# A change to a kernel

A Trainium2 kernel in raw Bass. Each change is traced through the code before it is run; then its result is given, and at the end why.

## The inputs

From the reference program:

~~~python
kernel_name = 'mk_vit_tower_cls_d1_tok_img256_r4_2c8682'
~~~

The reference program's inputs, by name, type and shape:

~~~text
x: float32 [16, 64, 56, 56]
cls_tok: float32 [1, 1, 64]
L0_tok_W1: float32 [576, 64]
L0_tok_b1: float32 [64]
L0_tok_W2: float32 [64, 576]
L0_tok_b2: float32 [576]
L0_tok_W3: float32 [576, 64]
L0_tok_b3: float32 [64]
L0_attn_A_diag: float32 [64]
L0_attn_B: float32 [64, 64, 2]
L0_attn_C: float32 [64, 64, 2]
L0_attn_D: float32 [64]
L0_attn_dt: float32 [64]
L0_ffn_W_gat: float32 [64, 16]
L0_ffn_att_src: float32 [4, 4]
L0_ffn_att_dst: float32 [4, 4]
L0_ffn_b_gat: float32 [16]
L0_ffn_ln_gamma: float32 [16]
L0_ffn_ln_beta: float32 [16]
L0_ffn_W1: float32 [4, 64, 128]
L0_ffn_b1: float32 [4, 128]
L0_ffn_W2: float32 [4, 128, 64]
L0_ffn_b2: float32 [4, 64]
L0_ffn_edge_index: int32 [2, 262144]
~~~

## The kernel

This version passes the check below. Parts that the changes do not touch are left out, as marked.

~~~python
import concourse.bass as bass
from concourse import mybir
from contextlib import ExitStack
f32 = mybir.dt.float32
i32 = mybir.dt.int32
bf16 = mybir.dt.bfloat16
ALU = mybir.AluOpType
ACT = mybir.ActivationFunctionType
AX = mybir.AxisListType
IMAGES, CH, SIDE = 16, 64, 56
TOKENS = SIDE * SIDE
SEQ = TOKENS + 1
NODES = IMAGES * SEQ
ROWS = 8
CHUNK = ROWS * SIDE
CHUNKS = TOKENS // CHUNK
STEPS = CHUNK + 1
PAD = SIDE + 2
TAPS = 9
FOLD = 4
FP = CHUNK // FOLD
HEADS, EXPERTS = 4, 4
HE = HEADS * EXPERTS
HIDDEN = 128
TW = HE + 2 * HEADS
VW = HEADS + HE
RW = 2 * HEADS + HE
GRAPH_NODES = 16 * 1024
EDGES = 262144
P = 128
COLS = EDGES // P
HALF = COLS // 2
KEY_BASE = 0x30000000
NODE_SHIFT = 14
NODE_MASK = (1 << NODE_SHIFT) - 1
SAMPLE = 32
SAMPLES = COLS // SAMPLE
GRAPH_IMAGES = -(-GRAPH_NODES // SEQ)
EPS = 1e-5
DENOM_EPS = 1e-16
BIG = 1.0e30
TAP_PAIRS = 4
TILES = 2 * TAP_PAIRS + 1
LAST_TILE = TILES - 1
SLOTS = 3
SLOT_ROWS = ROWS + 2
def run(image, first=0, last=CHUNKS):
    return [(image, c) for c in range(first, last)]
LANES = [run(0) + run(1) + run(2, 2) +
# ... lines 50 to 52 left out
NSTEP = len(LANES[0])
GRAPH_STEPS = 19
EMPTY = 4
TURNS = list(range(GRAPH_STEPS)) + [None] * EMPTY + list(range(GRAPH_STEPS, NSTEP)) + [None] * 4
assert len(LANES[1]) == NSTEP and sorted(LANES[0] + LANES[1]) == [(n, c) for n in range(IMAGES) for c in range(CHUNKS)]
def stored_after(j):
    nodes = set(range(0, NODES, SEQ))
    for lane in LANES:
        for image, c in lane[:j + 1]:
            n0 = image * SEQ + 1 + c * CHUNK
            nodes.update(range(n0, n0 + CHUNK))
    return {k for k in range(GRAPH_NODES // P) if nodes.issuperset(range(k * P, (k + 1) * P))}
TILES_AFTER = [sorted(stored_after(j) - (stored_after(j - 1) if j else set())) for j in range(GRAPH_STEPS)]
assert sum(len(t) for t in TILES_AFTER) == P
def spans(tiles):
    out = []
    for k in tiles:
        if out and out[-1][1] == k:
            out[-1][1] = k + 1
        else:
            out.append([k, k + 1])
    return out
SC = 128
SIZES = [SC] * (COLS // SC - 1) + [112, 16]
SCHUNKS = len(SIZES)
FROM = [sum(SIZES[:k]) for k in range(SCHUNKS)]
assert sum(SIZES) == COLS
def gathered(k):
    return 16 * sum(SIZES[k % 2:k + 1:2])
NO_EDGES = EDGES + P
NT = 512
FF = NT // P
PAIR = 2 * NT
OUT_PAIRS = -(-(NODES - GRAPH_NODES) // PAIR)
GRAPH_PAIRS = GRAPH_NODES // PAIR
PAIRS = OUT_PAIRS + GRAPH_PAIRS
GK = 89
GATE_BATCHES = [GRAPH_NODES, GRAPH_NODES + P * GK, NODES - P * GK]
NODE_BATCHES = [(0, 24), (24, 56), (56, 88), (88, 112), (112, 128)]
NB = 32
BACK = 8
AHEAD = 3
SORT_AT = 4
SEARCH_AT = 12
BUSY_FROM = 4
BUSY_COLS = 256
BUSY = 22
BUSY_ROWS = 4
BETWEEN = [lambda p: 0, lambda p: 11, lambda p: 3 * p, lambda p: 3 * p]
FIRST_SEARCHED = 112
STARTS_AT = 26
ENDS_AT = 22
RAW_AT = 26
PSUM_FROM = GRAPH_STEPS + 4
EARLY_STEPS = 17
SCAN_AFTER_TURN = {31: 0, 37: 1, 43: 2, 49: 3, 54: 4, 59: 5, 63: 6}
SCAN_AFTER_PAIR = {4: 7, 14: 8, 24: 9, 35: 10, 44: 11}
GROUP = 4
def turn_source(phase, back):
    src = 0
    for n in range(phase):
        src = 1 - src ^ n % 2
    return 1 - src ^ phase % 2 if back else src
SORTED_IN = 1 - turn_source(6, 1)
def wait(eng, sem, value):
    if value > 0:
        eng.wait_ge(sem, value)
def build(nc, x, cls_tok, tokW1, tokb1, tokW2, tokb2, tokW3, tokb3, A_diag, Bmat, Cmat, Dvec, dtv,
          W_gat, att_src, att_dst, b_gat, ln_gamma, ln_beta, W1, b1, W2, b2, edges, out):
    keys_d = nc.dram_tensor("keys_d", [P * SAMPLES, SAMPLE], f32, kind="Internal").ap()
    starts_d = nc.dram_tensor("starts_d", [GRAPH_NODES + 1, 1], i32, kind="Internal").ap()
    adst_d = nc.dram_tensor("adst_d", [EDGES + P, HEADS], f32, kind="Internal").ap()
    table = nc.dram_tensor("table", [NODES, TW], f32, kind="Internal").ap()
    h_tok = nc.dram_tensor("h_tok", [NODES, CH], f32, kind="Internal").ap()
    xnT = nc.dram_tensor("xnT", [CH, NODES], f32, kind="Internal").ap()
    partial = nc.dram_tensor("partial", [NO_EDGES + 1, RW], f32, kind="Internal").ap()
    outputs_d = nc.dram_tensor("outputs_d", [2 * GRAPH_PAIRS * P, FF * EXPERTS * CH], f32, kind="Internal").ap()
    gates = nc.dram_tensor("gates", [NODES, EXPERTS], f32, kind="Internal").ap()
    ctx = ExitStack()
    with ctx:
        def sb(name, shape, dt=f32):
            return ctx.enter_context(nc.sbuf_tensor(name, shape, dt))
        def sem(name):
            return ctx.enter_context(nc.semaphore(name))
# ... lines 137 to 178 left out
        HW = HEADS * SC
# ... lines 180 to 207 left out
        SB = SAMPLES // 4
# ... lines 209 to 213 left out
        ARENA = 28056
        arena = sb("arena", [P, ARENA])
        at = [0]
        def carve(shape, dt=f32, pool=arena, limit=ARENA):
            n = 1
            for d in shape:
# ... lines 220 to 231 left out
        def early(shape, dt=f32):
            return carve(shape, dt, early_words, HE * SC)
# ... lines 234 to 295 left out
        GATED = len(gated_y)
        ps = ctx.enter_context(nc.psum_tensor("ps", [P, 8 * NT]))
        def bank(n, k=1):
            return ps[:, n * NT:(n + k) * NT]
# ... lines 300 to 312 left out
        S = {n: sem(n) for n in names}
# ... lines 314 to 316 left out
        raws = [S["raw0"], S["raw1"]]
        gath = [[S["gath00"], S["gath01"]], [S["gath10"], S["gath11"]]]
        search = [S["search0"], S["search1"]]
        scattered = [S["scattered0"], S["scattered1"]]
        res_st = [S["res_st0"], S["res_st1"]]
# ... lines 322 to 324 left out
        yst = [S["yst0"], S["yst1"]]
        nrows = [[S["nrow00"], S["nrow01"]], [S["nrow10"], S["nrow11"]]]
        yin = [S[f"yin{n}"] for n in range(BACK)]
        WEIGHT_LOADS = 44
        FRONT_OVER = 4
        HALVES = 2 * OUT_PAIRS
# ... lines 331 to 333 left out
        off = bass.IndirectOffsetOnAxis
        def node_count(n, half, upto):
            return 16 * sum(j // GROUP % 2 == half for a, b in NODE_BATCHES[n % 2:n + 1:2] for j in range(a, min(b, upto)))
        def x_loads(s):
            return 10 + sum(2 for z in range(2) if LANES[z][s][1] in (0, CHUNKS - 1))
        def x_count(s):
            return 16 * sum(x_loads(t) for t in range(s % SLOTS, s + 1, SLOTS))
        def own_count(j):
            return 16 * sum(len(spans(TILES_AFTER[t])) for t in range(j % 2, j + 1, 2))
        def stage(turn, lag):
            return TURNS[turn - lag] if turn >= lag else None
        def begun(turn):
            return sum(s is not None for s in TURNS[:max(turn, 0)])
        def node_of(j, z):
            image, c = LANES[z][j]
            return image * SEQ + 1 + c * CHUNK
        def lower_upper(z):
            return slice(z * CH, (z + 1) * CH)
        def r3(ap):
            return ap.rearrange("p (r q) -> p r q", q=SIDE)
        def slot(tile, s):
            return tile[:, s % SLOTS, :].rearrange("p (r q) -> p r q", q=PAD)
        def tap_view(s, t):
            z, i = t % 2, t // 2
            if t == LAST_TILE:
                return r3(xc[:, s % SLOTS, :])
            if i == TAP_PAIRS - 1:
                return r3(xd[z][:, s % SLOTS, :])
            return slot(xa[z], s)[:, i:i + ROWS, 0:SIDE]
        def gate_of(s, t):
            return bank(1 + t % 3)[:, 0:CHUNK] if s >= PSUM_FROM else gate[t % 3]
        def pair_node(k):
            return (GRAPH_NODES + k * PAIR if k < OUT_PAIRS - 1 else
                    NODES - PAIR if k == OUT_PAIRS - 1 else (k - OUT_PAIRS) * PAIR)
        block = ctx.enter_context(nc.Block())
        @block.sync
        def _(sp):
# ... lines 371 to 374 left out
            def w(dst, src):
                n[0] += 1
                sp.dma_start(dst, src, allow_slow_non_contiguous=True).then_inc(S["weights_in"], 16)
# ... lines 378 to 408 left out
            def load_rows(s):
                for z in range(2):
# ... lines 411 to 414 left out
                    src = x[image, :, r0:r1, :]
                    va, done, h = slot(xa[z], s), xin[s % SLOTS], lower_upper(z)
                    vd, vc = r3(xd[z][:, s % SLOTS, :]), r3(xc[:, s % SLOTS, :])
                    top, bottom = int(c == 0), int(c == CHUNKS - 1)
                    right = slice(1, SIDE)
                    d(va[0:CH, rows, 1:1 + SIDE], src).then_inc(done, 16)
                    d(va[CH:P, rows, 0:SIDE], src).then_inc(done, 16)
                    d(vd[0:CH, top:ROWS, 0:SIDE - 1], x[image, :, r0:ROWS * c + ROWS - 1, right]).then_inc(done, 16)
                    d(vd[CH:P, :, 0:SIDE - 1], x[image, :, ROWS * c:ROWS * c + ROWS, right]).then_inc(done, 16)
                    d(vc[h, 0:ROWS - bottom, 0:SIDE - 1], x[image, :, ROWS * c + 1:r1, right]).then_inc(done, 16)
                    if top:
                        d(va[:, 0, :], zrow[:, :]).then_inc(done, 16)
                        d(vd[0:CH, 0, :], zrow[0:CH, 0:SIDE]).then_inc(done, 16)
                    if bottom:
                        d(va[:, SLOT_ROWS - 1, :], zrow[:, :]).then_inc(done, 16)
                        d(vc[h, ROWS - 1, :], zrow[h, 0:SIDE]).then_inc(done, 16)
            sp.wait_ge(S["pads_zero"], 1)
            for s in range(SLOTS):
# ... lines 433 to 441 left out
            def store_step(j):
                q = j % 2
                sp.wait_ge(S["tmH_out"], j + 1)
                sp.wait_ge(S["tmX_out"], j + 1)
                for z in range(2):
                    rows = slice(node_of(j, z), node_of(j, z) + CHUNK)
                    d(table[rows, :].rearrange("(p j) w -> p j w", j=FOLD),
                      t_out[q][0:FP, :, z * TW:(z + 1) * TW]).then_inc(tm_st[q], 16)
                    d(h_tok[rows, :].rearrange("(p j) w -> p j w", j=FOLD),
                      h_out[q][0:FP, :, lower_upper(z)]).then_inc(tm_st[q], 16)
                    d(xnT[:, rows], xn[q][lower_upper(z), :]).then_inc(tm_st[q], 16)
            def search_moves(s):
                if s == SEARCH_AT:
                    sp.wait_ge(S["starts_ready"], 1)
                    d(starts_d[0:GRAPH_NODES, :].rearrange("(p k) w -> p (k w)", p=P), found_i)\
                        .then_inc(S["starts_st"], 16)
                    d(starts_d[GRAPH_NODES:GRAPH_NODES + 1, :], ends_i[0:1, 0:1]).then_inc(S["starts_st"], 16)
                    sp.wait_ge(S["starts_st"], 32)
                    d(ends_i[:, :].rearrange("p (m j) -> p m j", j=FF), starts_d[1:GRAPH_NODES + 1, :]
                      .rearrange("(m p j) w -> p m (j w)", p=P, j=FF)).then_inc(S["ends_in"], 16)
                    d(starts_i.rearrange("p (m j) -> p m j", j=FF), starts_d[0:GRAPH_NODES, :]
                      .rearrange("(m p j) w -> p m (j w)", p=P, j=FF)).then_inc(S["ends_in"], 16)
            def load_own(j):
                q = j % 2
                sp.wait_ge(tm_st[q], 96 * (j // 2 + 1))
                if j >= 2:
                    wait(sp, own_in[q], own_count(j - 2))
                for k0, k1 in spans(TILES_AFTER[j]):
                    d(own_a[:, k0:k1, :], table[k0 * P:k1 * P, HE + HEADS:TW].rearrange("(k p) w -> p k w", p=P))\
                        .then_inc(own_in[q], 16)
            def load_raw(k):
                cols = slice(FROM[k] * HEADS, (FROM[k] + SIZES[k]) * HEADS)
                d(raw[k % 2][:, 0:SIZES[k], :].rearrange("p a b -> p (a b)"), adst_v[:, cols]).then_inc(raws[k % 2], 16)
            def scan_moves(k):
                sp.wait_ge(S["scan_used"], k + 1)
                d(partial_v[:, FROM[k] * RW:(FROM[k] + SIZES[k]) * RW],
                  ring[k % 2][:, 0:SIZES[k], :].rearrange("p a b -> p (a b)")).then_inc(res_st[k % 2], 16)
                if k + 2 < SCHUNKS:
                    load_raw(k + 2)
            sp.wait_ge(S["cls_st"], 48)
            for turn, s in enumerate(TURNS):
# ... lines 483 to 486 left out
                if j is not None:
                    store_step(j)
                if j is not None and 0 < j < GRAPH_STEPS:
                    load_own(j - 1)
                if j == GRAPH_STEPS - 1:
                    load_own(j)
                    sp.sem_inc(S["rows_ready"], 1)
                if s is not None and s + SLOTS < NSTEP:
                    sp.wait_ge(S["prod_done"], TILES * (s + 1))
                    load_rows(s + SLOTS)
                search_moves(s)
                if s == RAW_AT:
                    for done in scattered:
                        sp.wait_ge(done, 16 * P // 2)
                    load_raw(0)
                    load_raw(1)
# ... lines 503 to 520 left out
            def load_x(k):
                for z in range(2):
                    n0 = pair_node(k) + z * NT
                    d(xf[k % 2][lower_upper(z), :], xnT[:, n0:n0 + NT]).then_inc(ffx[k % 2], 16)
            def load_h(k):
                n0 = pair_node(k)
                d(hr[k % 2], h_tok[n0:n0 + PAIR, :].rearrange("(z p j) c -> p z j c", z=2, j=FF)).then_inc(ff[k % 2], 16)
                if k < OUT_PAIRS:
                    d(gf[k % 2], gates[n0:n0 + PAIR, :].rearrange("(z p j) c -> p z j c", z=2, j=FF))\
                        .then_inc(ff[k % 2], 16)
            def store_out(k):
                n0 = pair_node(k)
                if k < OUT_PAIRS:
                    sp.wait_ge(S["yo_done"], 2 * k + 2)
                else:
                    sp.wait_ge(S["halves_out"], 2 * (k - OUT_PAIRS) + 2)
                d(out[n0:n0 + PAIR, :].rearrange("(z p j) c -> p z j c", z=2, j=FF), yo[k % 2]).then_inc(ost[k % 2], 16)
# ... lines 538 to 541 left out
            for k in range(PAIRS):
# ... lines 543 to 545 left out
                if k < OUT_PAIRS:
# ... lines 547 to 549 left out
                    if k + 2 < OUT_PAIRS + 2:
                        load_h(k + 2)
                else:
                    for z in range(2):
                        hidx = 2 * (k - OUT_PAIRS) + z
# ... lines 555 to 560 left out
            def load_y(hidx):
                d(yback[hidx % BACK], outputs_d[hidx * P:(hidx + 1) * P, :]).then_inc(yin[hidx % BACK], 16)
            for hidx in range(BACK):
                load_y(hidx)
            for k in range(max(SCAN_AFTER_PAIR.values()) + 1, SCHUNKS - 1):
                scan_moves(k)
            sp.wait_ge(res_st[1 - last_ring], 16 * len(SIZES[1 - last_ring::2]))
            d(own.rearrange("p (m j) w -> p m (j w)", j=FF), table[0:GRAPH_NODES, :]
              .rearrange("(m p j) w -> p m (j w)", p=P, j=FF)).then_inc(S["rows_in"], 16)
# ... lines 570 to 584 left out
        def _(pool):
# ... lines 586 to 593 left out
            g.memset(center[:, :], 0.0)
            for t in (w1s, w2s, w3s):
                g.memset(t[:, :], 0.0)
            g.memset(wproj2[:, :], 0.0)
            g.memset(eps_c[:, :], EPS)
            g.memset(none[:, :], 0.0)
            g.iota(iota_i, pattern=[[1, P]], base=0, channel_multiplier=0)
            g.iota(node_i, pattern=[[1, P]], base=0, channel_multiplier=P)
            g.iota(part_i[:, :], pattern=[[1, 1]], base=0, channel_multiplier=1)
            g.drain()
            g.memset(none[:, 0:HEADS], -BIG)
            g.drain()
            for z in range(2):
                h = lower_upper(z)
                g.memset(mean[h, h], 1.0 / CH)
                g.memset(center[h, h], -1.0 / CH)
            g.drain()
            g.affine_select(out=ident[:, :], in_=ident[:, :], compare_op=ALU.not_equal, fill=1.0, base=0,
                            pattern=[[-1, P]], channel_multiplier=1)
            g.affine_select(out=shift, in_=shift, compare_op=ALU.not_equal, fill=1.0, base=1,
                            pattern=[[-1, P]], channel_multiplier=1)
            g.affine_select(out=below, in_=below, compare_op=ALU.not_equal, fill=1.0, base=-1,
                            pattern=[[-1, P]], channel_multiplier=1)
            g.affine_select(out=beyond, in_=beyond, compare_op=ALU.not_equal, fill=float(EDGES), base=1 - P,
                            pattern=[[1, 1]], channel_multiplier=1)
            g.affine_select(out=above, in_=above, compare_op=ALU.is_gt, fill=0.0, base=0,
                            pattern=[[1, P]], channel_multiplier=-1)
            g.drain()
            g.affine_select(out=center[:, :], in_=center[:, :], compare_op=ALU.not_equal,
                            fill=1.0 - 1.0 / CH, base=0, pattern=[[-1, P]], channel_multiplier=1)
            g.drain()
            g.nop().then_inc(S["consts"], 1)
            for t in (*xa, *xd, xc):
                g.memset(t, 0.0)
            g.memset(zrow[:, :], 0.0)
            for n in range(EXPERTS):
                g.memset(base[:, n:n + 1], float(EXPERTS - 1 - n))
            g.drain()
            g.nop().then_inc(S["pads_zero"], 1)
            def hold(done, value):
                pool.wait_ge(done, value)
                g.nop(nofuse=True)
            def group_landed(done, n):
                if n % GROUP == 0 and n >= 2 * GROUP:
                    m = n // GROUP
                    hold(done[m % 2], 16 * GROUP * (m // 2))
                return done[n // GROUP % 2]
            def node_group(n, j):
                half = j // GROUP % 2
                if j % GROUP == 0:
                    of = n if j - 2 * GROUP >= NODE_BATCHES[n][0] else n - 1
                    if of >= 0:
                        hold(nrows[of % 2][half], node_count(of, half, j - GROUP))
                return nrows[n % 2][half]
            def gather_group(k, i):
                half = i // GROUP % 2
                if i % GROUP == 0 and i >= 2 * GROUP:
                    hold(gath[k % 2][half], (gathered(k) - 16 * SIZES[k]) // 2 + 16 * (i // GROUP // 2 * GROUP))
                elif i % GROUP == 0 and k:
                    hold(gath[1 - k % 2][half], gathered(k - 1) // 2)
                return gath[k % 2][half]
            pool.wait_ge(S["keys_st"], 16)
            pool.wait_ge(S["search_ready"], 1)
            for k in range(P):
                done = group_landed(search, k)
                g.indirect_dma_start(out=blocks[:, k, :], out_offset=None, in_=keys_d[:, :],
                                     in_offset=off(ap=place[:, k:k + 1], axis=0)).then_inc(done, 16)
            pool.wait_ge(S["place_ready"], 1)
            pool.wait_ge(S["zeroed"], 32)
            def scatter(k, done):
                g.indirect_dma_start(out=adst_d, out_offset=off(ap=place[:, k:k + 1], axis=0),
                                     in_=own_a[:, k, :], in_offset=None).then_inc(done, 16)
            n = 0
            for j in range(EARLY_STEPS):
                wait(pool, own_in[j % 2], own_count(j))
                for k in TILES_AFTER[j]:
                    scatter(k, group_landed(scattered, n))
                    n += 1
            pool.wait_ge(S["rows_ready"], 1)
            g.indirect_dma_start(out=arow[:, :], out_offset=None, in_=table[0:GRAPH_NODES, :],
                                 in_offset=off(ap=idx[:, 0:1], axis=0)).then_inc(S["arow_in"], 16)
            for k in range(SCHUNKS):
                if k == 1:
                    for j in range(EARLY_STEPS, GRAPH_STEPS):
                        wait(pool, own_in[j % 2], own_count(j))
                        for tile_k in TILES_AFTER[j]:
                            scatter(tile_k, group_landed(scattered, n))
                            n += 1
                if k >= 2:
                    pool.wait_ge(res_st[k % 2], 16 * (k // 2))
                for j in range(FROM[k], FROM[k] + SIZES[k]):
                    done = gather_group(k, j - FROM[k])
                    g.indirect_dma_start(out=ring[k % 2][:, j - FROM[k], :], out_offset=None, in_=table[0:GRAPH_NODES, :],
                                         in_offset=off(ap=src_i[:, j:j + 1], axis=0)).then_inc(done, 16)
            for q in range(2):
                pool.wait_ge(res_st[q], 16 * len(SIZES[q::2]))
            g.indirect_dma_start(out=fix[:, :], out_offset=None, in_=partial[0:EDGES, :],
                                 in_offset=off(ap=idx[:, 1:2], axis=0)).then_inc(S["fix_in"], 16)
            pool.wait_ge(S["fixed_ready"], 1)
            g.indirect_dma_start(out=partial, out_offset=off(ap=idx[:, 2:3], axis=0), in_=fixed[:, :],
                                 in_offset=None).then_inc(S["fixed_st"], 16)
            pool.wait_ge(S["fixed_st"], 16)
            for n, (j0, j1) in enumerate(NODE_BATCHES):
                if n >= 2:
                    pool.wait_ge(S["node_used"], n - 1)
                for j in range(j0, j1):
                    done = node_group(n, j)
                    g.indirect_dma_start(out=nrow[n % 2][:, j - j0, :], out_offset=None, in_=partial[:, :],
                                         in_offset=off(ap=ends_i[:, j:j + 1], axis=0)).then_inc(done, 16)
        @block.tensor
        def _(pe):
# ... lines 705 to 707 left out
            N = IMAGES
# ... lines 709 to 724 left out
            def busy(b, n):
                for i in range(n):
                    mm(bank(b)[:, 0:BUSY_COLS], ident[:, :], w2[:, 0:BUSY_COLS], start=True, stop=True)
            def sort_turns():
# ... lines 729 to 735 left out
                for n in range(28):
                    phase, back, half = n // 4, n // 2 % 2, 1 - n % 2
                    busy(4 * back, BETWEEN[n % 4](phase))
                    pe.wait_ge(S["half_turned"] if back else S["sorted_part"], n // 4 * 2 + n % 2 + 1)
                    src = turn_source(phase, back)
                    for cb in range(half * 8, half * 8 + 8):
                        m = mm(bank(4 * back, 4)[:, cb * P:(cb + 1) * P], keys[src][:, cb * P:(cb + 1) * P],
                               ident[:, :], is_transpose=True)
# ... lines 744 to 746 left out
                for b in range(4):
                    pe.wait_ge(S["samples_ready"], b + 1)
                    for i in range(SB):
                        m = mm(bank(1)[:, 0:P], oh[b % 2][0][:, :, i], oh[b % 2][1][:, :, i],
                               start=b == 0 and i == 0, stop=b == 3 and i == SB - 1)
                    m.then_inc(S["samples_read"], 1)
                pe.wait_ge(S["rowbase_in"], 1)
# ... lines 754 to 759 left out
            def first_of_next_row(s):
                pe.wait_ge(S["starts_found"], 1)
                pe.wait_ge(S["hT_done"], s)
                mm(bank(4)[:, P:P + 1], below, start_f[:, 0:1], start=True, stop=True).then_inc(S["shifted"], 1)
            def turn_places():
                pe.wait_ge(S["place_f_ready"], 1)
                mm(bank(4)[:, 0:P], start_f, ident[:, :], is_transpose=True).then_inc(S["place_turned"], 1)
            def conv(s, turned):
                pe.wait_ge(xin[s % SLOTS], x_count(s))
                wait(pe, S["tmH_out"], turned)
                o = bank(0)[:, 0:CHUNK]
                for i in range(TAP_PAIRS):
                    for z in range(2):
                        mm(o[lower_upper(z), :], w1[:, i, :], tap_view(s, 2 * i + z), start=i == 0, stop=False,
                           skip_group_check=True)
                mm(o, w1s[:, :], tap_view(s, LAST_TILE), start=False, stop=True, skip_group_check=True)\
                    .then_inc(S["conv_done"], 1)
            def gate_pair(s, i):
                if i == 0:
                    pe.wait_ge(S["h1_done"], s + 1)
                wait(pe, S["prod_done"] if s >= PSUM_FROM else S["gate_done"], TILES * s + 2 * i - 1)
                for z in range(2):
                    mm(bank(1 + (2 * i + z) % 3)[:, 0:CHUNK], w2[lower_upper(z), i * P:(i + 1) * P],
                       h1[lower_upper(z), :], start=True, stop=True).then_inc(S["g_ps"], 1)
            def gate_last(s):
                pe.wait_ge(S["prod_done"] if s >= PSUM_FROM else S["gate_done"], TILES * s + LAST_TILE - 2)
                mm(bank(1 + LAST_TILE % 3)[:, 0:CHUNK], w2s[:, :], h1, start=True, stop=True).then_inc(S["g_ps"], 1)
            def project_pair(s, i, normed):
                if i == 0:
                    wait(pe, S["hT_done"], s)
                    wait(pe, S["ln2_done"], normed)
                pe.wait_ge(S["prod_done"], TILES * s + 2 * i + 2)
                for z in range(2):
                    mm(bank(4)[lower_upper(z), 0:CHUNK], w3[:, i, :], prod[:, 2 * i + z, :], start=i == 0, stop=False,
                       skip_group_check=True)
            def project_last(s):
                pe.wait_ge(S["prod_done"], TILES * s + TILES)
                mm(bank(4)[:, 0:CHUNK], w3s[:, :], prod[:, LAST_TILE, :], start=False, stop=True,
                   skip_group_check=True).then_inc(S["tok_done"], 1)
            conv(0, 0)
            for turn, s in enumerate(TURNS):
# ... lines 801 to 844 left out
                if j2 is not None:
                    pe.wait_ge(S["h2_done"], j2 + 1)
                    mm(bank(6)[:, 0:CHUNK], center[:, :], h2[j2 % 2], start=True, stop=True)\
                        .then_inc(S["cent2_done"], 1)
                if tok and s + 1 < NSTEP:
                    conv(s + 1, begun(turn - 3))
                if j2 is not None:
# ... lines 852 to 873 left out
            def hidden(k, ee):
                q = k % 2
                if ee == 0:
                    pe.wait_ge(ffx[q], 32 * (k // 2 + 1))
                wait(pe, S["hh_done"], EXPERTS * k + ee - 1)
                for z in range(2):
                    m = mm(hid[ee % 2][:, z * NT:(z + 1) * NT], fw1[lower_upper(z), ee, :], xf[q][lower_upper(z), :],
                           start=True, stop=True)
                m.then_inc(S["hid_done"], 1)
            def second(k, z):
                if z == 0:
                    pe.wait_ge(S["hh_done"], EXPERTS * k + EXPERTS)
                wait(pe, S["yT_done"], 2 * k + z)
                for ee in range(EXPERTS):
                    h, t = ee % 2, ee // 2
                    m = mm(sy[lower_upper(h), t * NT:(t + 1) * NT], fw2[:, ee, :], hh[k % 2][:, z, ee, :],
                           start=True, stop=True)
                m.then_inc(S["s_done"], 1)
            def turn(k, z):
                pe.wait_ge(S["yT_done"], 2 * k + z + 1)
                wait(pe, S["y_read"], 2 * k + z)
                for j in range(FF):
                    for t in range(2):
                        o = j * EXPERTS * CH + t * P
                        m = mm(yps[:, o:o + P], yT[z][:, t, j:NT:FF], ident[:, :], is_transpose=True)
                m.then_inc(S["y_done2"], 1)
# ... lines 900 to 935 left out
        def _(act):
# ... lines 937 to 942 left out
            N = IMAGES
# ... lines 944 to 956 left out
            def sort_copies():
                for phase in range(7):
                    for n, h in enumerate((1, 0)):
                        size = 2 ** (phase + 1)
                        cols = slice(h * HALF, (h + 1) * HALF)
                        act.wait_ge(S["turned"], 4 * phase + n + 1)
                        a(keys[turn_source(phase, 0)][:, cols].rearrange("p (m b) -> p m b", b=size)[:, :, size // 2:size],
                          bank(0, 4)[:, cols].rearrange("p (m b) -> p m b", b=size)[:, :, size // 2:size], ACT.Copy)\
                            .then_inc(S["upper_copied"], 1)
                    act.wait_ge(S["turned"], 4 * phase + 3)
                    a(keys[turn_source(phase, 1)][:, HALF:COLS], bank(4, 4)[:, HALF:COLS], ACT.Copy)\
                        .then_inc(S["upper_copied"], 1)
            def relu(s):
                act.wait_ge(S["conv_done"], s + 1)
                wait(act, S["g_ps"], TILES * s)
                a(h1, bank(0)[:, 0:CHUNK], ACT.Relu, bias=tb1[:, :]).then_inc(S["h1_done"], 1)
            def sigmoids(s, first, last):
                for t in range(first, last):
                    act.wait_ge(S["g_ps"], TILES * s + t + 1)
                    if s < PSUM_FROM:
                        wait(act, S["prod_done"], TILES * s + t - 2)
                    a(gate_of(s, t), bank(1 + t % 3)[:, 0:CHUNK], ACT.Sigmoid, bias=tb2[:, t // 2:t // 2 + 1])\
                        .then_inc(S["gate_done"], 1)
            def scan_exp(k):
                act.wait_ge(S["ex_in"], k + 1)
                n = SIZES[k]
                a(ex[:, :, :, 0:n], ex[:, :, :, 0:n], ACT.Exp).then_inc(S["ex_done"], 1)
            relu(0)
            for turn, s in enumerate(TURNS):
# ... lines 986 to 1027 left out
                if turn in SCAN_AFTER_TURN:
                    scan_exp(SCAN_AFTER_TURN[turn])
                if tok and s + 1 < NSTEP:
                    relu(s + 1)
                if tok:
# ... lines 1033 to 1038 left out
            def gate_fn(n, K, g):
                act.wait_ge(S["g_sq"], n + 1)
                a(r1[:, 0:K], r1[:, 0:K], ACT.Ln, scale=1.0 / HE, bias=eps_c[:, :])
                nc.scalar.drain()
                a(r1[:, 0:K], r1[:, 0:K], ACT.Exp, scale=-0.5).then_inc(S["g_std"], 1)
                act.wait_ge(S["g_e"], n + 1)
                a(g, g, ACT.Exp, scale=1.0 / HEADS).then_inc(S["g_ex"], 1)
# ... lines 1046 to 1050 left out
            def gelu(k, ee):
                act.wait_ge(S["hid_done"], EXPERTS * k + ee + 1)
                if ee == 0:
                    wait(act, S["s_done"], 2 * k - 2)
                a(hh[k % 2][:, :, ee, :], hid[ee % 2].rearrange("p (z n) -> p z n", z=2), ACT.Gelu,
                  bias=fb1[:, ee:ee + 1]).then_inc(S["hh_done"], 1)
            def with_bias(k, z):
                act.wait_ge(S["s_done"], 2 * k + z + 1)
                wait(act, S["y_done2"], 2 * k + z - 1)
                for t in range(2):
                    m = a(yT[z][:, t, :], sy[:, t * NT:(t + 1) * NT], ACT.Identity, bias=fb2[:, t:t + 1])
                m.then_inc(S["yT_done"], 1)
            def copy_out(k, z):
                m = k - OUT_PAIRS
                act.wait_ge(S["y_done2"], 2 * k + z + 1)
                wait(act, yst[z], 16 * m)
                a(ycopy[z], yps, ACT.Copy)
                nc.scalar.drain()
                nc.scalar.nop().then_inc(S["y_read"], 1)
                nc.scalar.nop().then_inc(S["y_copied"], 1)
# ... lines 1071 to 1097 left out
            def weights(n):
                j0, j1 = NODE_BATCHES[n]
                act.wait_ge(S["w_in"], n + 1)
                a(sw[:, :, 0:j1 - j0, :], sw[:, :, 0:j1 - j0, :], ACT.Exp).then_inc(S["w_ex"], 1)
            weights(0)
            for n, (j0, j1) in enumerate(NODE_BATCHES):
                gate_fn(len(GATE_BATCHES) + n, j1 - j0, g1[:, j0:j1, :])
                for hidx in range(j0 // FF, j1 // FF):
                    if n + 1 < len(NODE_BATCHES) and hidx == j1 // FF - AHEAD:
                        weights(n + 1)
                    k, z = OUT_PAIRS + hidx // 2, hidx % 2
# ... lines 1109 to 1114 left out
        def _(dve):
            v = nc.vector
            def seq(*ops):
                for op in ops:
                    op()
                    v.drain()
            def p_(n):
                return par[:, n:n + 1]
# ... lines 1123 to 1145 left out
            def exchange(src, dst, size, c0, n, mirrored=False, upper=None):
                halves = size // 2
                s4 = src[:, c0:c0 + n].rearrange("p (m b) -> p m b", b=size)
                h4 = s4 if upper is None else upper[:, c0:c0 + n].rearrange("p (m b) -> p m b", b=size)
                d4 = dst[:, c0:c0 + n].rearrange("p (m b) -> p m b", b=size)
                low, high = s4[:, :, 0:halves], h4[:, :, halves:size]
# ... lines 1152 to 1158 left out
            def stage_all(size, mirrored=False):
                exchange(keys[cur[0]], keys[1 - cur[0]], size, 0, COLS, mirrored)
                cur[0] = 1 - cur[0]
            def by_halves(sizes, after):
                first = cur[0]
                for h in (1, 0):
                    here = first
                    for size in sizes:
                        exchange(keys[here], keys[1 - here], size, h * HALF, HALF)
                        here = 1 - here
                    after(h, here)
                cur[0] = first if len(sizes) % 2 == 0 else 1 - first
            def signed(phase):
                def after(h, here):
                    cols = slice(h * HALF, (h + 1) * HALF)
                    v.tensor_scalar(keys[1 - here][:, cols], keys[here][:, cols], signs[:, phase + 1:phase + 2], None,
                                    ALU.mult).then_inc(S["sorted_part"], 1)
                return after
# ... lines 1177 to 1179 left out
            def sort_stages(n):
                for size, mirrored in early_stages[staged[0]:staged[0] + n]:
                    exchange(keys[cur[0]], keys[1 - cur[0]], size, 0, COLS, mirrored)
                    cur[0] = 1 - cur[0]
                    staged[0] += 1
            piece = [0]
            def sort_piece():
                size, mirrored = early_stages[staged[0]]
                cols = COLS // 2
                exchange(keys[cur[0]], keys[1 - cur[0]], size, piece[0] * cols, cols, mirrored)
                piece[0] += 1
                if piece[0] == 2:
                    piece[0] = 0
                    cur[0] = 1 - cur[0]
                    staged[0] += 1
# ... lines 1195 to 1259 left out
            N = IMAGES
# ... lines 1261 to 1276 left out
            def sort_rest():
# ... lines 1278 to 1280 left out
                for phase in range(7):
# ... lines 1282 to 1298 left out
                    if phase < 6:
                        by_halves([2 ** b for b in range(7, 0, -1)], signed(phase + 1))
                        cur[0] = 1 - cur[0]
                    else:
                        for b in range(7, 0, -1):
                            if b == BUSY_FROM:
# ... lines 1305 to 1332 left out
                dve.wait_ge(S["rowbase_done"], 1)
                v.tensor_copy(rowbase[:, :], bank(2)[:, 0:1])
                v.drain()
                seq(lambda: v.tensor_scalar(start_f, start_f, rowbase[:, 0:1], -1.0, ALU.add, ALU.add),
                    lambda: v.tensor_scalar(place[:, :], start_f, 0.0, None, ALU.max))
                v.nop().then_inc(S["search_ready"], 1)
                v.tensor_scalar(start_f, start_f, 0.0, None, ALU.max)
                v.tensor_copy(dst_f, dst_i)
                v.drain()
                v.nop().then_inc(S["prev_ready"], 1)
                v.tensor_copy(idx[:, 0:1], dst_f[:, 0:1])
                dve.wait_ge(S["prev_done"], 1)
                v.tensor_tensor(ns[:, 0:1], dst_f[:, 0:1], bank(0)[:, 0:1], ALU.is_equal)
                v.drain()
                v.nop().then_inc(S["prev_read"], 1)
                v.memset(ns[0:1, 0:1], 0.0)
            def segments():
                v.tensor_scalar(src_i[:, :], ki[SORTED_IN], NODE_MASK, None, ALU.bitwise_and)
                v.tensor_tensor(ns[:, 1:COLS], dst_f[:, 1:COLS], dst_f[:, 0:COLS - 1], ALU.is_equal)
                v.memset(car[:, :], 0.0)
                v.drain()
                v.memset(car[:, 0:HEADS], -BIG)
                v.drain()
            def first_starts():
                seq(lambda: v.tensor_tensor_scan(key, ns[:, :], ns[:, :], 1.0, ALU.mult, ALU.mult),
                    lambda: v.tensor_reduce(fs[:, :], key, AX.X, ALU.add),
                    lambda: v.tensor_reduce(hs[:, :], ns[:, :], AX.X, ALU.min),
                    lambda: v.tensor_scalar(hs[:, :], hs[:, :], -1.0, 1.0, ALU.mult, ALU.add),
                    lambda: v.tensor_scalar(idxf[:, 3:4], fs[:, :], 0.0, None, ALU.is_equal),
                    lambda: v.scalar_tensor_tensor(out=idxf[:, 0:1], in0=part_f[:, :], scalar=float(COLS), in1=fs[:, :],
                                                   op0=ALU.mult, op1=ALU.add),
                    lambda: v.tensor_tensor(idxf[:, 1:2], idxf[:, 0:1], idxf[:, 3:4], ALU.add),
                    lambda: v.tensor_scalar(idxf[:, 1:2], idxf[:, 1:2], -1.0, None, ALU.add),
                    lambda: v.tensor_scalar(idxf[:, 2:3], part_f[:, :], float(EDGES), None, ALU.add),
                    lambda: v.tensor_tensor(idxf[:, 2:3], idxf[:, 2:3], idxf[:, 1:2], ALU.subtract),
                    lambda: v.scalar_tensor_tensor(out=idxf[:, 2:3], in0=idxf[:, 2:3], scalar=idxf[:, 3:4],
                                                   in1=idxf[:, 1:2], op0=ALU.mult, op1=ALU.add),
                    lambda: v.tensor_copy(idx[:, 1:3], idxf[:, 1:3]))
            def keys_below(k0, k1):
                for done in search:
                    dve.wait_ge(done, 16 * k1 // 2)
                v.tensor_tensor(blocks[:, k0:k1, :], blocks[:, k0:k1, :], node_i[:, k0:k1].bitcast(f32).unsqueeze(2)
                                .broadcast_to([P, k1 - k0, SAMPLE]), ALU.is_lt)
                v.drain()
                v.tensor_reduce(incl[:, k0:k1], blocks[:, k0:k1, :], AX.X, ALU.add)
                v.drain()
            def node_starts():
                keys_below(FIRST_SEARCHED, P)
                seq(lambda: v.scalar_tensor_tensor(out=start_f, in0=start_f, scalar=float(SAMPLE),
                                                   in1=incl, op0=ALU.mult, op1=ALU.add))
                v.nop().then_inc(S["starts_found"], 1)
            def node_places():
                v.tensor_copy(found_i, start_f)
                v.memset(ends_i[0:1, 0:1], EDGES)
                v.tensor_tensor(incl[:, 0:P - 1], start_f[:, 1:P], start_f[:, 0:P - 1], ALU.is_equal)
                v.tensor_scalar(nb[:, :], start_f, -1.0, rowbase[:, 0:1], ALU.mult, ALU.add)
                dve.wait_ge(S["shifted"], 1)
                v.tensor_tensor(next_f[:, 0:1], bank(4)[:, P:P + 1], beyond, ALU.add)
                v.drain()
                v.nop().then_inc(S["starts_ready"], 1)
                seq(lambda: v.tensor_tensor(incl[:, P - 1:P], next_f[:, 0:1], start_f[:, P - 1:P], ALU.is_equal),
                    lambda: v.tensor_tensor(nb[:, :], nb[:, :], incl, ALU.mult),
                    lambda: v.tensor_tensor(start_f, start_f, nb[:, :], ALU.add))
                v.nop().then_inc(S["place_f_ready"], 1)
            def turned_places():
                dve.wait_ge(S["place_turned"], 1)
                v.tensor_copy(place[:, :], bank(4)[:, 0:P])
                v.drain()
                v.nop().then_inc(S["place_ready"], 1)
            def node_ends():
                dve.wait_ge(S["ends_in"], 32)
                seq(lambda: v.tensor_copy(incl, ends_i[:, :]),
                    lambda: v.tensor_copy(nb[:, :], starts_i),
                    lambda: v.tensor_tensor(nb[:, :], incl, nb[:, :], ALU.is_equal),
                    lambda: v.tensor_scalar(incl, incl, -1.0, None, ALU.add),
                    lambda: v.tensor_scalar(next_f, incl, -1.0, float(NO_EDGES), ALU.mult, ALU.add),
                    lambda: v.tensor_tensor(next_f, next_f, nb[:, :], ALU.mult),
                    lambda: v.tensor_tensor(incl, incl, next_f, ALU.add),
                    lambda: v.tensor_copy(ends_i[:, :], incl))
            def scan(k):
                q = k % 2
                n = SIZES[k]
                for done in gath[q]:
                    dve.wait_ge(done, gathered(k) // 2)
                dve.wait_ge(raws[q], 16 * (k // 2 + 1))
                rv = ring[q][:, 0:n, :].rearrange("p c w -> p w c")
# ... lines 1419 to 1461 left out
            def gated(s, first, last):
                for t in range(first, last):
                    dve.wait_ge(S["gate_done"], TILES * s + t + 1)
                    if t == 0:
                        wait(dve, S["tok_done"], s)
                    v.tensor_tensor(r3(prod[:, t, :]), tap_view(s, t), r3(gate_of(s, t)), ALU.mult)\
                        .then_inc(S["prod_done"], 1)
            def carry_of(j, z):
                image = LANES[z][j][0]
                return carry[:, 2 * image:2 * image + 2]
            rate_ps = bank(7)[:, CHUNK:CHUNK + 1]
            def scan_states(j, z, rate):
                image, c = LANES[z][j]
                init = carry_of(j, z) if c else start
                for n in range(2):
                    f = fin[2 * z + n]
                    v.tensor_tensor_scan(f, rate.broadcast_to([P, CHUNK]), f, init[:, n:n + 1], ALU.mult, ALU.add)
# ... lines 1479 to 1481 left out
            for turn, s in enumerate(TURNS):
# ... lines 1483 to 1518 left out
                if turn < SORT_AT:
                    sort_stages(2)
                if j1 is not None and not from_psum:
                    v.drain()
                    scan_states(j1, 0, p_(3))
                if tok:
                    gated(s, LAST_TILE, TILES)
                if turn < SORT_AT:
                    sort_stages(2)
                if j1 is not None and not from_psum:
                    scan_states(j1, 1, p_(3))
                if j0 is not None:
                    dve.wait_ge(S["std1_done"], j0 + 1)
                if s == PSUM_FROM:
                    v.tensor_copy(rate_ps, p_(3))
                if j1 is not None and from_psum:
                    v.drain()
                    for z in range(2):
# ... lines 1537 to 1563 left out
                if s == SEARCH_AT - 1:
                    v.tensor_scalar(rowbase[:, :], part_f[:, :], float(EDGES), None, ALU.add)
                    keys_below(0, FIRST_SEARCHED)
                if s == ENDS_AT:
                    node_ends()
# ... lines 1569 to 1574 left out
            def gate_fn(n, K, A1):
                T, G = th[:, 0:K, :], gt[:, 0:K, :]
                R, W = r1[:, 0:K], r2[:, 0:K, :]
                A2, A3 = g2[:, 0:K, :], g3[:, 0:K, :]
                def bc(t):
                    return t[:, :].unsqueeze(1).broadcast_to([P, K, HE])
# ... lines 1581 to 1686 left out
            for n, (k0, k1) in enumerate(NODE_BATCHES):
                K = k1 - k0
                nr = nrow[n % 2][:, 0:K, :]
                ks_n = slice(k0, k1)
                T = th[:, 0:K, :]
                old, new, summed = sw[:, 0, 0:K, :], sw[:, 1, 0:K, :], msum[:, 0:K, :]
                def heads(t):
                    return t.rearrange("p k (h x) -> p k h x", x=EXPERTS)
                def wide(t):
                    return t.unsqueeze(3).broadcast_to([P, K, HEADS, EXPERTS])
                for half in range(2):
                    dve.wait_ge(nrows[n % 2][half], node_count(n, half, k1))
                seq(lambda: v.tensor_tensor(new, nr[:, :, 0:HEADS], self_e[:, ks_n, :], ALU.max),
                    lambda: v.tensor_tensor(old, nr[:, :, 0:HEADS], new, ALU.subtract),
# ... lines 1701 to 1712 left out
                gate_fn(len(GATE_BATCHES) + n, K, g1[:, ks_n, :])
                for hidx in range(k0 // FF, k1 // FF):
                    dve.wait_ge(yin[hidx % BACK], 16 * (hidx // BACK + 1))
                    wait(dve, S["halves_summed"], hidx - GATED + 1)
# ... lines 1717 to 1723 left out
_TAP_ORDER = [0, 1, 3, 4, 6, 7, 2, 5, 8]
def kernel(**inputs):
# ... lines 1726 to 1729 left out
    def by_tap(w):
        r = w.reshape(CH, TAPS, -1).transpose(1, 0, 2)[_TAP_ORDER]
        return np.ascontiguousarray(r.reshape(TAPS * CH, -1))
# ... lines 1733 to 1752 left out
    args = [nc.dram_tensor("in_" + k, a.shape, mybir.dt.from_np(a.dtype), kind="ExternalInput").ap()
            for k, a in arrays.items()]
    args.append(nc.dram_tensor("out", [NODES, CH], f32, kind="ExternalOutput").ap())
# ... lines 1756 to 1759 left out
~~~

## The check

Each version is built for the chip and then run in the instruction-level simulator with its race detector on. The run must end, and the outputs must be finite and agree with the reference within bounds. A version can fail by a data race, a semaphore race, a deadlock, NaN or inf, wrong values, a read of memory that it has not written, or a refusal by the build. The simulator fills memory that was never written with NaN and refuses most reads of bytes that still belong to an earlier tile.

## Change 1, to the kernel above

~~~diff
--- before.py
+++ after.py
@@ -630,28 +630,12 @@
                 g.memset(base[:, n:n + 1], float(EXPERTS - 1 - n))
             g.drain()
             g.nop().then_inc(S["pads_zero"], 1)
-            def hold(done, value):
-                pool.wait_ge(done, value)
-                g.nop(nofuse=True)
             def group_landed(done, n):
-                if n % GROUP == 0 and n >= 2 * GROUP:
-                    m = n // GROUP
-                    hold(done[m % 2], 16 * GROUP * (m // 2))
                 return done[n // GROUP % 2]
             def node_group(n, j):
-                half = j // GROUP % 2
-                if j % GROUP == 0:
-                    of = n if j - 2 * GROUP >= NODE_BATCHES[n][0] else n - 1
-                    if of >= 0:
-                        hold(nrows[of % 2][half], node_count(of, half, j - GROUP))
-                return nrows[n % 2][half]
+                return nrows[n % 2][j // GROUP % 2]
             def gather_group(k, i):
-                half = i // GROUP % 2
-                if i % GROUP == 0 and i >= 2 * GROUP:
-                    hold(gath[k % 2][half], (gathered(k) - 16 * SIZES[k]) // 2 + 16 * (i // GROUP // 2 * GROUP))
-                elif i % GROUP == 0 and k:
-                    hold(gath[1 - k % 2][half], gathered(k - 1) // 2)
-                return gath[k % 2][half]
+                return gath[k % 2][i // GROUP % 2]
             pool.wait_ge(S["keys_st"], 16)
             pool.wait_ge(S["search_ready"], 1)
             for k in range(P):
~~~

### Trace

1. The diff, hunk by hunk. There is one hunk, in the Pool block.
 - `hold(done, value)`, a `pool.wait_ge` followed by `g.nop(nofuse=True)`, is deleted.
 - `group_landed` loses its hold. It serves `search` (128 gathers into `blocks`) and `scattered` (128 scatters into `adst_d`).
 - `node_group` loses its hold and keeps the semaphore choice `nrows[n % 2][j // GROUP % 2]` for gathers into `nrow`.
 - `gather_group` loses both holds and keeps `gath[k % 2][i // GROUP % 2]` for gathers into `ring`.
 No shape, index, operand or increment changes.

2. Waits that leave. The old `group_landed`, with GROUP = 4, did this:
 - n = 0..7: no hold.
 - n = 8: m = 2, `hold(done[0], 64)`.
 - n = 12: m = 3, `hold(done[1], 64)`.
 - n = 64: m = 16, `hold(done[0], 512)`.
 - n = 112: m = 28, `hold(done[0], 896)`.
 - n = 116: m = 29, `hold(done[1], 896)`.
 - n = 124: m = 31, `hold(done[1], 960)`.
 Each hold demanded everything issued so far on that semaphore. In the new code none of these exist, so after `search_ready` the Pool queue issues all 128 search gathers with no wait between them.

3. Semaphore selection is unchanged in value. Old `half = i // GROUP % 2` with `gath[k % 2][half]` equals the new expression, and likewise for `nrows`. Totals on every semaphore therefore stay as they were. No waiter can starve on a changed count, so a deadlock from this side is closed by the unchanged `.then_inc(done, 16)` lines.

4. Do the `gath` waits in `scan` stay exact? `scan(k)` waits `gathered(k) // 2` on both halves of `gath[k % 2]`.
 - k = 0: SIZES[0] = 128, `gathered(0)` = 2048, so 1024 per half; 16 groups per half x 4 x 16 = 1024.
 - k = 2: 4096, so 2048 per half.
 - k = 15: size 112 makes 28 groups, 14 per half, 896 more on each.
 - k = 16: size 16 makes 4 groups, 2 per half, 128 more on each.
 The next increments on the same pair come from chunk k + 2, which Pool issues only after `pool.wait_ge(res_st[k % 2], 16 * (k // 2))` with its own k. At chunk 2 that value is 16, the store of chunk 0, which sync issues after `scan_used` >= 1. When the wait for chunk k is evaluated, no gather beyond chunk k can have incremented that pair, so the full total means all have landed. Chunk k + 1 uses the other pair. This use does not depend on the removed holds.

5. Do the `nrows` waits stay exact? The Vector engine waits `node_count(n, half, k1)` for a whole batch. Batch 0 is j = 0..23: six groups, three per half, 192 each. Batch 2 shares the pair and is issued only after `pool.wait_ge(S["node_used"], n - 1)`, which is 1 for n = 2. The increment of `node_used` is in left-out lines, though its name and value say batch 0 has been consumed. Batch 4 waits for 2. The waits cover complete batches, so no partial count arises.

6. Do the `scattered` waits stay exact? Sync at `s == RAW_AT` waits `16 * P // 2` = 1024 on both. There are 128 scatters, 64 per semaphore, 64 x 16 = 1024: the grand total. Only complete landing meets it. The `own_in` waits before each step's scatters are untouched, so the source rows of `own_a` still arrive first.

7. Do the `search` waits stay exact? There are two readers through `keys_below(k0, k1)`, which waits `16 * k1 // 2` on both semaphores.
 - `keys_below(FIRST_SEARCHED, P)`: 16 * 128 // 2 = 1024 on each, the grand total, exact.
 - `keys_below(0, FIRST_SEARCHED)` at `s == SEARCH_AT - 1`: 16 * 112 // 2 = 896 on each, against an eventual 1024. This is a partial count.

8. The partial count by hand, semaphore `search0`. Gathers k = 0..3, 8..11, ..., 104..107 are 14 groups, 56 gathers, 896. Gathers 112..115 and 120..123 add 64 and 64.
 Before the change, gather 112 was issued only after `search0` had reached 896, so 896 could only be made of the 56 intended gathers. On `search1`, gather 116 came after the hold of 896, with the same effect. The value named exactly one set of increments.
 After the change, could 896 be made otherwise? All 64 gathers on `search0` may be in flight. If gather 104 is still missing its 16 and gather 112 has landed, the sum is 55 x 16 + 16 = 896, and the wait passes while `blocks[:, 104, :]` is still being written.

9. Does something else order 112..127 behind the earlier gathers? They are issued on one Pool queue. The Trainium skill's page "DMA: Bandwidth & Descriptors" states that two DMAs through the same engine are not ordered in their writes, that nothing orders DMAs across the 16 engines, and that two DMAs in flight sharing a semaphore let a wait pass on the later DMA's early completions. Its strongly ordered increments work per SDMA engine, while the semaphore sums 16 of them: a fast engine's +1 for gather 112 can stand in for a slow engine's missing +1 for gather 104. Issue order does not close the question.

10. Does a Vector or sync wait order Pool's later gathers after `keys_below(0, 112)`? Pool waits only `keys_st`, `search_ready` once, and then runs through k = 0..127. The next wait, `place_ready`, comes after the loop. No printed line closes it. The increments of the last 16 gathers are concurrent with the Vector wait of 896.

11. What is read behind that wait? `v.tensor_tensor(blocks[:, k0:k1, :], ...)` reads and rewrites `blocks` columns 0..111 in place. A late gather would collide with that access, so a data race on `blocks` is the consequence of the same loose wait. The wait itself is the earlier point: several sets of increments can satisfy 896.

12. Remaining concern: the outstanding load on the Pool queue. The removed cross-chunk hold `hold(gath[1 - k % 2][half], ...)` limited gathers in flight rather than protecting a reader. The skill's hang page names too many descriptors for the carveout as a hang cause. Whether the simulator models this cannot be read from the printed lines, so it ranks below.

13. Weighing. The `ring`, `nrow` and `adst_d` consumers wait for full totals and are sound. The one consumer of a partial total, `keys_below(0, FIRST_SEARCHED)`, relied on the hold at n = 112 and 116. Without them the wait for 896 of 1024 is ambiguous on both semaphores. The forecast is a semaphore race there, ahead of the data race on `blocks` and of any queue overflow. A detector that treats the Pool queue as completing in order would let the version pass.

Verdict before the run: it fails with a semaphore race (chance of passing: 13 in 100).

### Result

The version failed with a semaphore race.

~~~text
SemaphoreRace: DVE (I-21829) waits for semaphore $127 search0 >= 896, which can be met by Pool (I-1909) (incremented it to 16), Pool (I-1912) (incremented it to 32), Pool (I-1915) (incremented it to 48), Pool (I-1918) (incremented it to 64), Pool (I-1933) (incremented it to 80), Pool (I-1936) (incremented it to 96), Pool (I-1939) (incremented it to 112), Pool (I-1942) (incremented it to 128), Pool (I-1957) (incremented it to 144), Pool (I-1960) (incremented it to 160), Pool (I-1963) (incremented it to 176), Pool (I-1966) (incremented it to 192), Pool (I-1981) (incremented it to 208), Pool (I-1984) (incremented it to 224), Pool (I-1987) (incremented it to 240), Pool (I-1990) (incremented it to 256), Pool (I-2005) (incremented it to 272), Pool (I-2008) (incremented it to 288), Pool (I-2011) (incremented it to 304), Pool (I-2014) (incremented it to 320), Pool (I-2029) (incremented it to 336
~~~

## Trying a fix

Step 8 found this fault. The message, which is cut, names DVE's wait for `search0` >= 896 in `keys_below(0, FIRST_SEARCHED)`, now reachable by increments from gathers 112 onwards. Waiting for all 1024 on both semaphores removes the choice and restores no hold.

~~~diff
--- before.py
+++ after.py
@@ -1355,5 +1355,5 @@
             def keys_below(k0, k1):
                 for done in search:
-                    dve.wait_ge(done, 16 * k1 // 2)
+                    dve.wait_ge(done, 16 * P // 2)
                 v.tensor_tensor(blocks[:, k0:k1, :], blocks[:, k0:k1, :], node_i[:, k0:k1].bitcast(f32).unsqueeze(2)
                                 .broadcast_to([P, k1 - k0, SAMPLE]), ALU.is_lt)
~~~

Each `search` semaphore receives 64 increments of 16, so 1024 can only mean that all its gathers landed, for either call of `keys_below`. Pool's 128 gathers wait on nothing that follows this Vector wait, so no deadlock arises. The `gath`, `nrows` and `scattered` waits name full totals behind unchanged waits. The remaining risk is a left-out partial wait, or a limit on outstanding Pool DMAs that the first message hid; both seem unlikely. Chance of passing: 84 in 100.

The patched version passed the check.

The run confirms that waiting for 1024 on both semaphores closes the race with no hold restored; the patched version was not run on a chip. It cures the fault with more order than needed: the first `keys_below` now also waits for gathers 112..127, whose columns it does not read, so their overlap with that comparison is given up. No other printed wait needs mending.

## Why change 1 failed

The rule comes from the DMA page of the Trainium skill: DMAs in flight are not ordered in completion, and a shared semaphore's partial count can be met by a later one. Before the change, the holds at n = 112 and 116 ordered the later increments after those that the wait counted. On a chip the page reports stale reads from this pattern; here `blocks` could be compared before a gather lands. That harm is possible, not run.

The trace in hindsight. The forecast was right, by the real cause. Step 8 decided it, and step 9 supplied the missing completion order; both hold. One side remark, in step 5, is wrong if its "Batch 4 waits for 2" means the value of `node_used`: `n - 1` is 3 for n = 4, so Pool waits for 3 there. The argument of step 5 is not hurt, since 3 covers batch 2, which shares the pair with batch 4.

Step 4 rested on the left-out increment of `scan_used`, and step 5 on that of `node_used`. The patched version leaves the removed holds out and passes, which supports steps 4 to 6 and settles the queue-load doubt of step 12 for the check only; for the chip it stays open. The data race of step 11 would follow from the same wait, and the check reports none in the patched version.

To carry over. When a change removes waits between DMAs that share semaphores, compare each consumer's wait with the total of all the increments that can have reached that semaphore by then. A value below that total names no particular DMAs unless the increments that it does not count are ordered after that wait, or after the increments that it counts.
